# A change to a kernel

A Trainium2 kernel in Tile for eight cores. Each change is traced through the code before it is run; then its result is given, and at the end why.

## The inputs

From the reference program:

~~~python
kernel_name = 'mk_seq_postln_d1_jaxref_r4_73cf97'
~~~

The reference program's inputs, by name, type and shape, before any split over the cores:

~~~text
L0_attn_hidden_states: bfloat16 [2, 1024, 512]
L0_attn_Wq: bfloat16 [512, 2048]
L0_attn_Wk: bfloat16 [512, 2048]
L0_attn_Wv: bfloat16 [512, 2048]
L0_attn_Wo: bfloat16 [2048, 512]
L0_ffn_w_router: bfloat16 [512]
L0_ffn_wq: bfloat16 [512, 2048]
L0_ffn_bq: bfloat16 [2048]
L0_ffn_wk: bfloat16 [512, 1024]
L0_ffn_bk: bfloat16 [1024]
L0_ffn_wv: bfloat16 [512, 1024]
L0_ffn_bv: bfloat16 [1024]
L0_ffn_wo: bfloat16 [2048, 512]
L0_ffn_w_gate: bfloat16 [512, 2048]
L0_ffn_w_up: bfloat16 [512, 2048]
L0_ffn_w_down: bfloat16 [2048, 512]
L0_ffn_ln1_w: bfloat16 [512]
L0_ffn_ln2_w: bfloat16 [512]
~~~

## The kernel

This version passes the check below.

~~~python
import numpy as np
import concourse.bass as bass
from concourse import mybir
BF = mybir.dt.bfloat16
F16 = mybir.dt.float16
F32 = mybir.dt.float32
U32 = mybir.dt.uint32
ACT = mybir.ActivationFunctionType
ALU = mybir.AluOpType
AX = mybir.AxisListType
ALL = ("core_a", "core_b", "hbm")
def input_shard_spec():
    return {
        "L0_attn_Wq": (None, ALL),
        "L0_attn_Wk": (None, ALL),
        "L0_attn_Wv": (None, ALL),
        "L0_ffn_wq": (None, ALL),
        "L0_ffn_bq": (ALL,),
        "L0_ffn_wk": (None, ALL),
        "L0_ffn_bk": (ALL,),
        "L0_ffn_wv": (None, ALL),
        "L0_ffn_bv": (ALL,),
    }
def _tables():
    pos = np.arange(1024, dtype=np.float32)
    inv = (1.0 / 10000.0 ** (np.arange(0, 128, 2, dtype=np.float32) / np.float32(128))).astype(np.float32)
    ang = (pos[:, None] * inv[None, :]).astype(np.float32)
    cs = np.concatenate([np.cos(ang)] * 2 + [np.sin(ang)] * 2, axis=1).reshape(8, 128, 256)
    tok = (np.arange(8)[:, None, None] * 128 + np.arange(128)[None, :, None] + np.array([0, 1024])[None, None, :])
    j = (np.arange(8)[None, :] * 128 + np.arange(128)[:, None])
    thr = np.zeros((8, 128, 8, 128), np.float32)
    for r in range(8):
        i = r * 128 + np.arange(128)
        thr[r] = np.where(j[:, :, None] < i[None, None, :], 1e-37, 0.0)
    return cs.astype(np.float16), tok.astype(np.float16), thr
def kernel(tc, ins, outs):
    import ml_dtypes
    nc = tc.nc
    out = outs[0]
    x = ins["L0_attn_hidden_states"]
    G8 = [list(range(8))]
    SC = 128.0 ** -0.5
    cs_np, tok_np, thr_np = _tables()
    cs_d = nc.inline_tensor(cs_np, name="cs_table")
    tok_d = nc.inline_tensor(tok_np, name="tok_table")
    thr_d = nc.inline_tensor(thr_np.astype(ml_dtypes.bfloat16), name="thr_table")
    eye = np.eye(128, dtype=np.float32)
    eyeb_d = nc.inline_tensor(eye.astype(ml_dtypes.bfloat16), name="eye_bf")
    eyeh_d = nc.inline_tensor(eye.astype(np.float16), name="eye_h")
    eyef_d = nc.inline_tensor(eye, name="eye_f")
    iota_d = nc.inline_tensor(np.broadcast_to(np.arange(128, dtype=np.float32), (128, 128)).copy(), name="iota_f")
    corner = np.zeros((128, 2, 64), np.float32)
    corner[64:, 0, :] = -1e30
    corner[:64, 1, :] = -1e30
    corner_d = nc.inline_tensor(corner.astype(ml_dtypes.bfloat16), name="corner")
    selm = np.zeros((128, 2, 128), np.float16)
    selm[0, 0, :] = 1.0
    selm[1:3, 1, :] = 1.0
    selm_d = nc.inline_tensor(selm, name="selm")
    nc.scalar.preload_act_table_set("natural_log_exp_and_others")
    with tc.sbuf_pool(name="w", bufs=1) as wp, tc.psum_pool(name="ps", bufs=2) as pp:
        pid = nc.sync.partition_id()
        def load(shape, dt, name, src, eng=None):
            t = wp.tile(shape, dt, name=name)
            (eng or nc.sync).dma_start(out=t[:], in_=src)
            return t
        eyeb = load([128, 128], BF, "eyeb", eyeb_d[:, :], nc.scalar)
        xx = wp.tile([128, 8192], BF, name="xx", tag="big")
        x0 = xx[:, 0:4096].rearrange("p (t d) -> p t d", d=512)
        xT0 = xx[:, 4096:8192].rearrange("p (k t) -> p k t", t=1024)
        x0v = x[0, :, :].rearrange("(t p) d -> p t d", p=128)
        nc.sync.dma_start(out=x0[:, 0:2, :], in_=x0v[:, 0:2, :])
        wqkv = [wp.tile([128, 4, 256], BF, name=f"w{nm}_sb") for nm in "qkv"]
        def loadw(i, eng):
            nm = ("L0_attn_Wq", "L0_attn_Wk", "L0_attn_Wv")[i]
            eng.dma_start(out=wqkv[i][:], in_=ins[nm].rearrange("(k p) n -> p k n", p=128))
        loadw(0, nc.scalar)
        loadw(1, nc.scalar)
        nc.sync.dma_start(out=x0[:, 2:4, :], in_=x0v[:, 2:4, :])
        nc.sync.dma_start(out=x0[:, 4:6, :], in_=x0v[:, 4:6, :])
        nc.sync.dma_start(out=x0[:, 6:8, :], in_=x0v[:, 6:8, :])
        loadw(2, nc.scalar)
        cornerb = load([128, 2, 64], BF, "cornerb", corner_d[:, :, :])
        eyeh = load([128, 128], F16, "eyeh", eyeh_d[:, :])
        xr = load([128, 2, 512], BF, "xr", x[:, bass.ds(pid * 128, 128), :].rearrange("b p d -> p b d"))
        cst = load([128, 256], F16, "cst", cs_d[bass.ds(pid, 1), :, :].rearrange("a p d -> (a p) d"))
        tok = load([128, 2], F16, "tok", tok_d[bass.ds(pid, 1), :, :].rearrange("a p d -> (a p) d"))
        wo_sb = wp.tile([128, 16, 512], BF, name="wo_sb")
        thr = load([128, 8, 128], BF, "thr", thr_d[bass.ds(pid, 1), :, :, :].rearrange("a p r d -> (a p) r d"))
        eyef = load([128, 128], F32, "eyef", eyef_d[:, :])
        iota = load([128, 128], F32, "iota", iota_d[:, :])
        selt = load([128, 2, 128], F16, "selt", selm_d[:, :, :])
        wr = load([128, 512], BF, "wr", ins["L0_ffn_w_router"][:].partition_broadcast(128))
        ln_bf = wp.tile([128, 2, 4], BF, name="ln_bf")
        nc.sync.dma_start(out=ln_bf[:, 0, :], in_=ins["L0_ffn_ln1_w"].rearrange("(k p) -> p k", p=128))
        nc.sync.dma_start(out=ln_bf[:, 1, :], in_=ins["L0_ffn_ln2_w"].rearrange("(k p) -> p k", p=128))
        fin_w = wp.tile([128, 4, 512], BF, name="fin_w", tag="t4")
        nc.sync.dma_start(out=fin_w[:, :, 0:256], in_=ins["L0_ffn_wq"].rearrange("(k p) n -> p k n", p=128))
        nc.sync.dma_start(out=fin_w[:, :, 256:384], in_=ins["L0_ffn_wk"].rearrange("(k p) n -> p k n", p=128))
        nc.sync.dma_start(out=fin_w[:, :, 384:512], in_=ins["L0_ffn_wv"].rearrange("(k p) n -> p k n", p=128))
        bias_r = wp.tile([1, 384], BF, name="bias_r")
        nc.sync.dma_start(out=bias_r[:, 0:256], in_=ins["L0_ffn_bq"][:].unsqueeze(0))
        nc.sync.dma_start(out=bias_r[:, 256:384], in_=ins["L0_ffn_bk"][:].unsqueeze(0))
        bv_bf = wp.tile([128, 1], BF, name="bv_bf")
        nc.sync.dma_start(out=bv_bf[:], in_=ins["L0_ffn_bv"].rearrange("(h p) -> p h", p=128))
        fwo_sb = wp.tile([128, 16, 512], BF, name="fwo_sb")
        wg_sb = wp.tile([128, 4, 2048], BF, name="wg_sb")
        wd_sb = wp.tile([128, 16, 512], BF, name="wd_sb")
        def pieces(dst, nm, pat):
            src = ins[nm].rearrange(pat, p=128)
            n = dst.shape[1] // 4
            return [(dst[:, n * i : n * (i + 1), :], src[:, n * i : n * (i + 1), :]) for i in range(4)]
        bulk = pieces(wo_sb, "L0_attn_Wo", "(h p) n -> p h n") + pieces(fwo_sb, "L0_ffn_wo", "(h p) n -> p h n")
        bulk += pieces(wg_sb, "L0_ffn_w_gate", "(k p) n -> p k n") + pieces(wd_sb, "L0_ffn_w_down", "(h p) n -> p h n")
        def load_after(inst, n):
            for _ in range(min(n, len(bulk))):
                dst, src = bulk.pop(0)
                d = nc.sync.dma_start(out=dst, in_=src)
                tc.add_manual_dep(
                    d.ins,
                    inst.ins.name,
                    mybir.DependencyInfo(mybir.DependencyClass.Sync, mybir.DependencyReason.DATA),
                    reason="the weights leave the queues free for the exchanges",
                )
        ones_f = wp.tile([128, 128], F32, name="ones_f")
        nc.gpsimd.memset(ones_f[:], 1.0)
        ones_h = wp.tile([128, 1], F16, name="ones_h")
        nc.gpsimd.memset(ones_h[:], 1.0)
        mean_h = wp.tile([128, 128], F16, name="mean_h")
        nc.gpsimd.memset(mean_h[:], 1.0 / 512.0)
        eps5 = wp.tile([128, 1], F32, name="eps5")
        nc.gpsimd.memset(eps5[:], 1e-5)
        eps6 = wp.tile([128, 1], F32, name="eps6")
        nc.gpsimd.memset(eps6[:], 1e-6)
        ext = wp.tile([128, 2, 128], F16, name="ext")
        nc.gpsimd.memset(ext[:], 0.0)
        nc.gpsimd.tensor_copy(ext[:, :, 0], tok[:])
        ln_f = wp.tile([128, 2, 4], F32, name="ln_f")
        nc.gpsimd.tensor_copy(ln_f[:], ln_bf[:])
        bv_f = wp.tile([128, 1], F32, name="bv_f")
        nc.gpsimd.tensor_copy(bv_f[:], bv_bf[:])
        w7 = wp.tile([128, 4, 896], F16, name="w7")
        lnq = wp.tile([128, 4], F32, name="lnq")
        nc.gpsimd.tensor_scalar_mul(lnq[:], ln_f[:, 0, :], SC)
        for k in range(4):
            nc.gpsimd.tensor_scalar_mul(w7[:, k, 0:256], fin_w[:, k, 0:256], lnq[:, k : k + 1])
            nc.gpsimd.tensor_scalar_mul(w7[:, k, 256:384], fin_w[:, k, 256:384], ln_f[:, 0, k : k + 1])
            nc.gpsimd.tensor_scalar_mul(w7[:, k, 768:896], fin_w[:, k, 384:512], ln_f[:, 0, k : k + 1])
        for k in range(4):
            src = w7[:, k, 0:384].rearrange("p (i u f) -> p i u f", i=3, u=2)
            dst = w7[:, k, 384:768].rearrange("p (i u f) -> p i u f", i=3, u=2)
            nc.gpsimd.tensor_scalar_mul(dst[:, :, 0, :], src[:, :, 1, :], -1.0)
            nc.gpsimd.tensor_copy(dst[:, :, 1, :], src[:, :, 0, :])
        brow = wp.tile([128, 768], F16, name="brow")
        nc.gpsimd.memset(brow[:], 0.0)
        nc.gpsimd.tensor_scalar_mul(brow[0:1, 0:256], bias_r[:, 0:256], SC)
        nc.gpsimd.tensor_copy(brow[0:1, 256:384], bias_r[:, 256:384])
        bs = brow[0:1, 0:384].rearrange("p (i u f) -> p i u f", i=3, u=2)
        bd = brow[0:1, 384:768].rearrange("p (i u f) -> p i u f", i=3, u=2)
        nc.gpsimd.tensor_scalar_mul(bd[:, :, 0, :], bs[:, :, 1, :], -1.0)
        nc.gpsimd.tensor_copy(bd[:, :, 1, :], bs[:, :, 0, :])
        wsum = wp.tile([128, 1], F32, name="wsum")
        xT1 = wp.tile([128, 8, 4, 128], BF, name="xT1")
        rh = [[wp.tile([128, 8, 128], F16, name=f"rh{b}{h}") for h in range(2)] for b in range(2)]
        sall = [wp.tile([128, 8, 1], F32, name=f"sall{b}") for b in range(2)]
        rx = [wp.tile([128, 8, 112], F16, name=f"rx{b}") for b in range(2)]
        hall = [wp.tile([128, 8, 112], F16, name=f"hall{b}") for b in range(2)]
        ra = wp.tile([128, 2, 8, 32], F16, name="ra")
        tall = [wp.tile([128, 8, 512], BF, name=f"tall{b}") for b in range(2)]
        fin_all = wp.tile([128, 2, 512], BF, name="fin_all")
        idx_all = wp.tile([128, 2], F32, name="idx_all")
        def ps(tag, shape, dt=F32):
            return pp.tile(shape, dt, name=f"ps_{tag}", tag=tag)
        shared = [xT1[:], fin_all[:], idx_all[:], ra[:]]
        for b in range(2):
            shared += [rh[b][0][:], rh[b][1][:], sall[b][:], rx[b][:], hall[b][:], tall[b][:]]
        with tc.collective(replica_groups=G8, shared_outs=shared, sems=17) as cc:
            sems = list(cc.sems)
            def allgather(dst, src, pat="R p f -> S p R f", **kw):
                s = sems.pop()
                n = cc.remote_dma_broadcast_einops(dst, src, remote_sem=s, repeat=pat, **kw)
                cc.wait_inc(s, n, acquire=[dst])
            def alltoall(dst, src):
                s = sems.pop()
                n = cc.remote_dma_broadcast_einops(dst, src, remote_sem=s, rearrange="R p S f -> S p R f")
                cc.wait_inc(s, n, acquire=[dst])
            def xpose(t):
                pt = ps("A" if t % 2 else "B", [128, 4, 128], BF)
                for k in range(4):
                    nc.tensor.transpose(pt[:, k, :], x0[:, t, k * 128 : (k + 1) * 128], eyeb[:])
                if t % 2:
                    nc.scalar.activation(xT0[:, :, t * 128 : (t + 1) * 128], pt[:], ACT.Copy)
                else:
                    nc.vector.tensor_copy(xT0[:, :, t * 128 : (t + 1) * 128], pt[:])
            QT = [[wp.tile([128, 1024], F16, name=f"QT{b}{h}", tag=f"QT{h}") for h in range(2)] for b in range(2)]
            KT = [[wp.tile([128, 1024], F16, name=f"KT{b}{h}", tag=f"KT{h}") for h in range(2)] for b in range(2)]
            V = [wp.tile([128, 8, 256], F16, name=f"V{b}") for b in range(2)]
            def xcols(b, k, t0, t1):
                if b == 0:
                    return xT0[:, k, t0 * 128 : t1 * 128]
                return xT1[:, t0:t1, k, :] if t1 - t0 > 1 else xT1[:, t0, k, :]
            def proj(dst, w_sb, b, h, scale, c):
                pq = ps("A", [128, 512])
                for k in range(4):
                    nc.tensor.matmul(pq[:], w_sb[:, k, h * 128 : (h + 1) * 128], xcols(b, k, 4 * c, 4 * c + 4), start=(k == 0), stop=(k == 3))
                nc.scalar.activation(dst[:, c * 512 : (c + 1) * 512], pq[:], ACT.Copy, scale=scale)
            def projV(b, t2):
                pv = ps("A", [128, 2, 256])
                for u in range(2):
                    for k in range(4):
                        t = 2 * t2 + u
                        nc.tensor.matmul(pv[:, u, :], xcols(b, k, t, t + 1), wqkv[2][:, k, :], start=(k == 0), stop=(k == 3))
                nc.scalar.activation(V[b][:, 2 * t2 : 2 * t2 + 2, :], pv[:], ACT.Copy)
            def attn_pair(b, h, i0, av):
                tp = ps("T", [128, 2, 384], F16)
                rng = []
                for i in (i0, i0 + 1):
                    lo, hi = max(0, i - 1), min(7, i + 1)
                    n = hi - lo + 1
                    off = lo - (i - 1)
                    rng.append((i, lo, n, off))
                    s = ps("S", [128, 384])
                    a, e = off * 128, (off + n) * 128
                    nc.tensor.matmul(s[:, a:e], QT[b][h][:, i * 128 : (i + 1) * 128], KT[b][h][:, lo * 128 : (hi + 1) * 128], start=True, stop=False)
                    if n == 3:
                        sv = s[:].rearrange("p (a f) -> p a f", f=64)[:, 0:6:5, :]
                        nc.tensor.matmul(sv, eyeb[:], cornerb[:], start=False, stop=True)
                    elif i == 0:
                        nc.tensor.matmul(s[:, 320:384], eyeb[:], cornerb[:, 1, :], start=False, stop=True)
                    else:
                        nc.tensor.matmul(s[:, 0:64], eyeb[:], cornerb[:, 0, :], start=False, stop=True)
                    nmx = wp.tile([128, 1], F32, name="nmx", bufs=4)
                    nc.vector.tensor_reduce(nmx[:], s[:, a:e], axis=AX.X, op=ALU.max, negate=True)
                    p = wp.tile([128, 384], F16, name="p", bufs=4)
                    sm = wp.tile([128, 1], F32, name="sm", bufs=4)
                    nc.scalar.activation(p[:, a:e], s[:, a:e], ACT.Exp, bias=nmx[:], accum_out=sm[:])
                    rs = wp.tile([128, 1], F32, name="rs", bufs=4)
                    nc.vector.reciprocal(rs[:], sm[:])
                    nc.vector.tensor_scalar_mul(p[:, a:e], p[:, a:e], rs[:])
                    for c in range(n):
                        c0 = (off + c) * 128
                        nc.tensor.transpose(tp[:, i - i0, c0 : c0 + 128], p[:, c0 : c0 + 128], eyeh[:])
                pT = wp.tile([128, 768], F16, name="pT", bufs=3)
                a = rng[0][3] * 128
                e = 384 + (rng[1][3] + rng[1][2]) * 128
                tpf = tp[:].rearrange("p u f -> p (u f)")
                if (i0 // 2) % 2 == 0:
                    nc.vector.tensor_copy(pT[:, a:e], tpf[:, a:e])
                else:
                    nc.scalar.activation(pT[:, a:e], tpf[:, a:e], ACT.Copy)
                for i, lo, n, off in rng:
                    for c in range(n):
                        c0 = (i - i0) * 384 + (off + c) * 128
                        last = nc.tensor.matmul(av[:, (i % 4) * 128 : (i % 4 + 1) * 128], V[b][:, lo + c, h * 128 : (h + 1) * 128], pT[:, c0 : c0 + 128], start=(c == 0), stop=(c == n - 1))
                return last
            def attn_head(b, h, after):
                aT = wp.tile([128, 8, 128], F16, name="aT", bufs=2)
                for half in range(2):
                    av = ps("B", [128, 512])
                    for q in range(2):
                        last = attn_pair(b, h, 4 * half + 2 * q, av)
                        for fn in after[2 * half + q]:
                            fn(last) if fn is L1 or fn is L2 else fn()
                    nc.vector.tensor_copy(aT[:, 4 * half : 4 * half + 4, :], av[:].rearrange("p (a f) -> p a f", f=128))
                alltoall(rh[b][h][:], aT[:])
            def L1(last):
                load_after(last, 1)
            def L2(last):
                load_after(last, 2)
            def Q(b, h, c):
                return lambda: proj(QT[b][h], wqkv[0], b, h, SC, c)
            def K(b, h, c):
                return lambda: proj(KT[b][h], wqkv[1], b, h, 1.0, c)
            def Vp(b, t2):
                return lambda: projV(b, t2)
            z = [wp.tile([128, 512], F16, name=f"z{b}") for b in range(2)]
            cr = [wp.tile([128, 1], F32, name=f"cr{b}") for b in range(2)]
            to = [wp.tile([128, 512], BF, name=f"to{b}") for b in range(2)]
            sc = [wp.tile([128, 1], F32, name=f"sc{b}") for b in range(2)]
            xsT = wp.tile([128, 4, 2, 16], F32, name="xsT")
            hown = wp.tile([128, 2, 112], F16, name="hown")
            qk1 = [wp.tile([128, 3, 128], F16, name=f"qk1{b}") for b in range(2)]
            qk2 = [wp.tile([128, 3, 128], F16, name=f"qk2{b}") for b in range(2)]
            ks0 = wp.tile([128, 128], F16, name="ks0")
            fv = [wp.tile([128, 128], F16, name=f"fv{b}") for b in range(2)]
            Y = [None, None]
            def wo_part(b, h):
                if h == 0:
                    Y[b] = ps("A", [128, 512])
                    nc.tensor.matmul(Y[b][:], eyeb[:], xr[:, b, :], start=True, stop=False)
                for g in range(8):
                    nc.tensor.matmul(Y[b][:], rh[b][h][:, g, :], wo_sb[:, 2 * g + h, :], start=False, stop=(h == 1 and g == 7))
            def score(b):
                y = Y[b]
                st = wp.tile([128, 6], F32, name="st")
                mv = wp.tile([128, 2], F32, name="mv")
                yw = wp.tile([128, 1], F32, name="yw")
                junk = wp.tile([128, 512], BF, name="junk")
                nc.vector.bn_stats(st[:], y[:])
                nc.vector.bn_aggr(mv[:], st[:])
                rstd = wp.tile([128, 1], F32, name="rstd")
                nc.scalar.activation(rstd[:], mv[:, 1:2], ACT.Ln, bias=eps5[:])
                nc.scalar.activation(rstd[:], rstd[:], ACT.Exp, scale=-0.5)
                nc.vector.scalar_tensor_tensor(junk[:], y[:], 1.0, wr[:], ALU.mult, ALU.mult, accum_out=yw[:])
                t0 = wp.tile([128, 1], F32, name="t0")
                nc.vector.tensor_scalar(t0[:], mv[:, 0:1], wsum[:], yw[:], ALU.mult, ALU.subtract)
                nc.vector.scalar_tensor_tensor(sc[b][:], t0[:], -1.0, rstd[:], ALU.mult, ALU.mult)
                allgather(sall[b][:], sc[b][:])
                nmr = wp.tile([128, 1], F32, name="nmr")
                nc.vector.scalar_tensor_tensor(nmr[:], mv[:, 0:1], -1.0, rstd[:], ALU.mult, ALU.mult)
                nc.scalar.activation(z[b][:], y[:], ACT.Identity, bias=nmr[:], scale=rstd[:])
                nc.vector.tensor_copy(ext[:, b, 1:2], sc[b][:])
                nc.vector.tensor_sub(ext[:, b, 2:3], sc[b][:], ext[:, b, 1:2])
                nc.vector.tensor_scalar(cr[b][:], mv[:, 1:2], rstd[:], rstd[:], ALU.mult, ALU.mult)
                nc.scalar.activation(cr[b][:], cr[b][:], ACT.Ln, bias=eps5[:], scale=4.0)
                nc.scalar.activation(cr[b][:], cr[b][:], ACT.Exp, scale=-0.5)
            def plain_rows(b):
                nc.vector.tensor_scalar(to[b][:], z[b][:], cr[b][:], 2.0, ALU.mult, ALU.mult)
                allgather(tall[b][:], to[b][:])
                nc.sync.dma_start(out=out[b, :, :].rearrange("(r p) f -> p r f", p=128), in_=tall[b][:])
            def select(b):
                dg = wp.tile([128, 128], F32, name="dg")
                nc.vector.tensor_scalar_mul(dg[:], eyef[:], sc[b][:])
                srow = ps("B", [128, 128])
                nc.tensor.matmul(srow[:], ones_f[:], dg[:], start=True, stop=True)
                srs = wp.tile([128, 128], F32, name="srs")
                nc.scalar.activation(srs[:], srow[:], ACT.Copy)
                t4 = wp.tile([128, 2048], F16, name="t4", tag="t4")
                gm = t4[:, 0:1024].rearrange("p (r i) -> p r i", i=128)
                gx = t4[:, 1024:1920].rearrange("p (s k c) -> p s k c", s=8, k=7)
                rk = ps("B", [128, 1])
                for r in range(8):
                    nc.vector.scalar_tensor_tensor(gm[:, r, :], srs[:], sall[b][:, r, :], thr[:, r, :], ALU.subtract, ALU.is_lt)
                for r in range(8):
                    nc.tensor.matmul(rk[:], gm[:, r, :], ones_h[:], start=(r == 0), stop=(r == 7))
                rks = wp.tile([128, 1], F32, name="rks")
                nc.vector.tensor_copy(rks[:], rk[:])
                sel = wp.tile([128, 128], F16, name="sel")
                nc.vector.tensor_scalar(sel[:], iota[:], rks[:], None, ALU.is_equal)
                for k0, k1 in ((0, 4), (4, 7)):
                    g = ps("S", [128, 4, 128])
                    for k in range(k0, k1):
                        if k < 4:
                            lhs = z[b][:, k * 128 : (k + 1) * 128]
                        elif k < 6:
                            lhs = cst[:, (k - 4) * 128 : (k - 3) * 128]
                        else:
                            lhs = ext[:, b, :]
                        nc.tensor.matmul(g[:, k - k0, :], lhs, sel[:], start=True, stop=True)
                    gv = g[:, 0 : k1 - k0, :].rearrange("p k (s c) -> p s k c", c=16)
                    if k0 == 0:
                        nc.vector.tensor_copy(gx[:, :, k0:k1, :], gv)
                    else:
                        nc.scalar.activation(gx[:, :, k0:k1, :], gv, ACT.Copy)
                alltoall(rx[b][:], gx.rearrange("p s k c -> p s (k c)"))
            def own_slots(b):
                xs = ps("B", [128, 112])
                for r in range(8):
                    nc.tensor.matmul(xs[:], eyeh[:], rx[b][:, r, :], start=(r == 0), stop=(r == 7))
                nc.vector.tensor_copy(hown[:, b, :], xs[:])
                allgather(hall[b][:], hown[:, b, :])
                nc.scalar.activation(xsT[:, :, b, :], xs[:, 0:64].rearrange("p (k c) -> p k c", c=16), ACT.Copy)
            def slot_attention(b):
                H = hall[b]
                nk = 128 * (b + 1)
                sq = wp.tile([128, 4, 128], F16, name="sq")
                Hk = H[:, :, 0:64].rearrange("p r (k c) -> p k r c", c=16)
                nc.vector.tensor_mul(sq[:].rearrange("p k (r c) -> p k r c", c=16), Hk, Hk)
                hT = wp.tile([128, 4, 128], F16, name="hT")
                eT = wp.tile([128, 128], F16, name="eT")
                nc.vector.tensor_copy(eT[:].rearrange("p (r c) -> p r c", c=16), H[:, :, 96:112])
                nc.vector.tensor_copy(hT[:].rearrange("p k (r c) -> p k r c", c=16), Hk)
                pq = [ps("A", [128, 3, 128]) for _ in range(2)]
                for u in range(2):
                    for i in range(3):
                        col = (3 * u + i) * 128
                        for k in range(4):
                            nc.tensor.matmul(pq[u][:, i, :], w7[:, k, col : col + 128], H[:, :, k * 16 : (k + 1) * 16], start=(i == 0 and k == 0), stop=False)
                ms = ps("B", [128, 129])
                for k in range(4):
                    nc.tensor.matmul(ms[:, 0:128], mean_h[:], sq[:, k, :], start=(k == 0), stop=(k == 3))
                for k in range(4):
                    nc.tensor.matmul(ms[:, 128:129], sq[:, k, :], mean_h[:, 0:1], start=(k == 0), stop=(k == 3))
                lnm = wp.tile([128, 129], F32, name="lnm")
                nc.scalar.activation(lnm[:], ms[:], ACT.Ln, bias=eps6[:])
                inv = wp.tile([128, 128], F16, name="inv")
                nc.scalar.activation(inv[:], lnm[:, 0:128], ACT.Exp, scale=0.5)
                rr = wp.tile([128, 129], F32, name="rr")
                nc.scalar.activation(rr[:], lnm[:], ACT.Exp, scale=-0.5)
                csr = wp.tile([128, 2, 128], F32, name="csr")
                nc.vector.tensor_tensor(
                    csr[:].rearrange("p j (r c) -> p j r c", c=16),
                    H[:, :, 64:96].rearrange("p r (j c) -> p j r c", c=16),
                    rr[:, 0:128].rearrange("p (r c) -> p r c", c=16).unsqueeze(1).broadcast_to([128, 2, 8, 16]),
                    ALU.mult,
                )
                for u in range(2):
                    for i in range(3):
                        col = (3 * u + i) * 128
                        nc.tensor.matmul(pq[u][:, i, :], brow[:, col : col + 128], inv[:], start=False, stop=(i == 2))
                nc.vector.tensor_mul(qk1[b][:], pq[0][:], csr[:, 0:1, :].broadcast_to([128, 3, 128]))
                nc.vector.tensor_mul(qk2[b][:], pq[1][:], csr[:, 1:2, :].broadcast_to([128, 3, 128]))
                if b == 0:
                    nc.vector.tensor_add(ks0[:], qk1[0][:, 2, :], qk2[0][:, 2, :])
                pv = ps("B", [128, 128])
                for k in range(4):
                    nc.tensor.matmul(pv[:], hT[:, k, :], w7[:, k, 768:896], start=(k == 0), stop=(k == 3))
                nc.scalar.activation(fv[b][:], pv[:], ACT.Copy, scale=rr[:, 128:129])
                ok = ps("T", [128, 129])
                nc.tensor.matmul(ok[:, 0:128], selt[:, 0, :], eT[:], start=True, stop=True)
                nc.tensor.matmul(ok[:, 128:129], eT[:], eyeh[:, 0:1], start=True, stop=True)
                okc = wp.tile([128, 1], F32, name="okc")
                nc.vector.tensor_copy(okc[:], ok[:, 128:129])
                mk = wp.tile([128, 128], BF, name="mk")
                nc.vector.tensor_scalar(mk[:], ok[:, 0:128], okc[:], -1e30, ALU.is_gt, ALU.mult)
                ga = wp.tile([128, 8, 2, 16], F16, name="ga")
                av = ps("B", [128, 2, 128])
                for h in range(2):
                    s = ps("S", [128, 256])
                    qs = (qk1[b][:, h, :], qk2[b][:, h, :])
                    if b == 1:
                        for u in range(2):
                            nc.tensor.matmul(s[:, 0:128], qs[u], ks0[:], start=(u == 0), stop=(u == 1))
                    o = b * 128
                    nc.tensor.matmul(s[:, o : o + 128], eyeb[:], mk[:], start=True, stop=False)
                    for u in range(2):
                        for w, kk in enumerate((qk1[b], qk2[b])):
                            nc.tensor.matmul(s[:, o : o + 128], qs[u], kk[:, 2, :], start=False, stop=(u == 1 and w == 1))
                    nmx = wp.tile([128, 1], F32, name="fnmx", bufs=4)
                    nc.vector.tensor_reduce(nmx[:], s[:, 0:nk], axis=AX.X, op=ALU.max, negate=True)
                    p = wp.tile([128, 256], F16, name="fp", bufs=4)
                    sm = wp.tile([128, 1], F32, name="fsm", bufs=4)
                    nc.scalar.activation(p[:, 0:nk], s[:, 0:nk], ACT.Exp, bias=nmx[:], accum_out=sm[:])
                    rs = wp.tile([128, 1], F32, name="frs", bufs=4)
                    nc.vector.reciprocal(rs[:], sm[:])
                    nc.vector.tensor_scalar_mul(p[:, 0:nk], p[:, 0:nk], rs[:])
                    tp = ps("T", [128, 256], F16)
                    for c in range(b + 1):
                        nc.tensor.transpose(tp[:, c * 128 : (c + 1) * 128], p[:, c * 128 : (c + 1) * 128], eyeh[:])
                    pT = wp.tile([128, 256], F16, name="fpT", bufs=4)
                    if h == 0:
                        nc.vector.tensor_copy(pT[:, 0:nk], tp[:, 0:nk])
                    else:
                        nc.scalar.activation(pT[:, 0:nk], tp[:, 0:nk], ACT.Copy)
                    for c in range(b + 1):
                        nc.tensor.matmul(av[:, h, :], fv[c][:], pT[:, c * 128 : (c + 1) * 128], start=(c == 0), stop=(c == b))
                    avv = av[:, h, :].rearrange("p (s c) -> p s c", c=16)
                    if h == 0:
                        nc.vector.tensor_scalar_add(ga[:, :, h, :], avv, bv_f[:])
                    else:
                        nc.scalar.activation(ga[:, :, h, :], avv, ACT.Identity, bias=bv_f[:])
                alltoall(ra[:, b], ga[:].rearrange("p s h c -> p s (h c)"))
            for t in range(4):
                xpose(t)
            for fn in (Q(0, 0, 0), K(0, 0, 0), Vp(0, 0), Vp(0, 1)):
                fn()
            for t in range(4, 8):
                xpose(t)
            pt = ps("T", [128, 4, 128], BF)
            for k in range(4):
                nc.tensor.transpose(pt[:, k, :], xr[:, 1, k * 128 : (k + 1) * 128], eyeb[:])
            xT1o = wp.tile([128, 512], BF, name="xT1o")
            ev = nc.vector.tensor_copy(xT1o[:], pt[:].rearrange("p k t -> p (k t)"))
            allgather(xT1[:].rearrange("p r k t -> p r (k t)"), xT1o[:])
            load_after(ev, 2)
            attn_head(0, 0, [
                [L1, Q(0, 0, 1), K(0, 0, 1), Vp(0, 2)],
                [L1, Vp(0, 3), Q(0, 1, 0)],
                [L2, K(0, 1, 0), Q(0, 1, 1)],
                [L2, K(0, 1, 1)],
            ])
            wu_t = wp.tile([128, 8192], BF, name="wu_t", tag="big")
            wu_sb = wu_t[:].rearrange("p (k n) -> p k n", k=4)
            bulk.extend(pieces(wu_sb, "L0_ffn_w_up", "(k p) n -> p k n"))
            attn_head(0, 1, [
                [L1, Q(1, 0, 0), K(1, 0, 0)],
                [L2, Vp(1, 0), Vp(1, 1)],
                [L1, Q(1, 0, 1), K(1, 0, 1)],
                [L2, Vp(1, 2), Vp(1, 3)],
            ])
            nc.vector.reduce_sum(wsum[:], wr[:], axis=AX.X)
            attn_head(1, 0, [
                [L2, Q(1, 1, 0), K(1, 1, 0)],
                [L2, lambda: wo_part(0, 0)],
                [L2, Q(1, 1, 1), lambda: wo_part(0, 1), lambda: score(0)],
                [L2, K(1, 1, 1)],
            ])
            attn_head(1, 1, [
                [lambda: select(0)],
                [lambda: own_slots(0)],
                [lambda: plain_rows(0)],
                [lambda: slot_attention(0)],
            ])
            wo_part(1, 0)
            wo_part(1, 1)
            score(1)
            select(1)
            own_slots(1)
            ix = ps("T", [16, 2])
            for b in range(2):
                nc.tensor.matmul(ix[:, b : b + 1], hown[:, b, 96:112], eyeh[:, 0:1], start=True, stop=True)
            ixs = wp.tile([16, 2], F32, name="ixs")
            nc.vector.tensor_copy(ixs[:], ix[:])
            slot_attention(1)
            plain_rows(1)
            gs = ps("T", [128, 2, 16])
            nc.tensor.matmul(gs[:], selt[:, 1, :], hown[:, :, 96:112], start=True, stop=True)
            gt = wp.tile([128, 32], F32, name="gt")
            nc.scalar.activation(gt[:], gs[:].rearrange("p b c -> p (b c)"), ACT.Exp, scale=-1.0)
            nc.vector.tensor_scalar_add(gt[:], gt[:], 1.0)
            nc.vector.reciprocal(gt[:], gt[:])
            xg = wp.tile([128, 4, 32], F16, name="xg")
            xsf = xsT[:].rearrange("p k b c -> p k (b c)")
            nc.vector.tensor_add(xg[:], xsf, xsf)
            allgather(idx_all[:], ixs[:], "R p f -> S (R p) f")
            idx_u = wp.tile([128, 2], U32, name="idx_u")
            nc.vector.tensor_copy(idx_u[:], idx_all[:])
            xo = ps("B", [128, 4, 2, 16])
            for k in range(4):
                for hh in range(16):
                    nc.tensor.matmul(xo[:, k], fwo_sb[:, hh, k * 128 : (k + 1) * 128], ra[:, :, hh // 2, (hh % 2) * 16 : (hh % 2 + 1) * 16], start=(hh == 0), stop=(hh == 15))
            xof = xo[:].rearrange("p k b c -> p k (b c)")
            x1 = wp.tile([128, 4, 32], F32, name="x1")
            nc.vector.tensor_add(x1[:], xof, xsf)
            h2 = wp.tile([128, 4, 32], F16, name="h2")
            nc.vector.tensor_mul(h2[:], x1[:], ln_f[:, 1, :].unsqueeze(2).broadcast_to([128, 4, 32]))
            sq2 = wp.tile([128, 4, 32], F16, name="sq2")
            nc.scalar.activation(sq2[:], x1[:], ACT.Square)
            ms2 = ps("T", [128, 32])
            for k in range(4):
                nc.tensor.matmul(ms2[:], mean_h[:], sq2[:, k, :], start=(k == 0), stop=(k == 3))
            rr2 = wp.tile([128, 32], F32, name="rr2")
            nc.scalar.activation(rr2[:], ms2[:], ACT.Ln, bias=eps6[:])
            nc.scalar.activation(rr2[:], rr2[:], ACT.Exp, scale=-0.5)
            rb = rr2[:].unsqueeze(1).broadcast_to([128, 4, 32])
            hm = wp.tile([128, 16, 32], F16, name="hm")
            for q in range(4):
                pg = ps("A", [128, 4, 32])
                pu = ps("S", [128, 4, 32])
                for c in range(4):
                    col = (4 * q + c) * 128
                    for k in range(4):
                        nc.tensor.matmul(pg[:, c, :], wg_sb[:, k, col : col + 128], h2[:, k, :], start=(k == 0), stop=(k == 3))
                    for k in range(4):
                        nc.tensor.matmul(pu[:, c, :], wu_sb[:, k, col : col + 128], h2[:, k, :], start=(k == 0), stop=(k == 3))
                gr = wp.tile([128, 4, 32], F32, name="gr")
                nc.vector.tensor_mul(gr[:], pg[:], rb)
                sg = wp.tile([128, 4, 32], F32, name="sg")
                nc.scalar.activation(sg[:], gr[:], ACT.Silu)
                ur = wp.tile([128, 4, 32], F32, name="ur")
                nc.vector.tensor_mul(ur[:], pu[:], rb)
                nc.vector.tensor_mul(hm[:, 4 * q : 4 * q + 4, :], sg[:], ur[:])
            dn = ps("B", [128, 4, 32])
            for k in range(4):
                for c in range(16):
                    nc.tensor.matmul(dn[:, k, :], wd_sb[:, c, k * 128 : (k + 1) * 128], hm[:, c, :], start=(c == 0), stop=(c == 15))
            nc.scalar.preload_act_table_set("natural_log_exp_and_others")
            gb = gt[:].unsqueeze(1).broadcast_to([128, 4, 32])
            x1m = wp.tile([128, 4, 32], F32, name="x1m")
            nc.vector.tensor_sub(x1m[:], x1[:], xsf)
            f0 = wp.tile([128, 4, 32], F32, name="f0")
            nc.vector.tensor_add(f0[:], x1m[:], dn[:])
            fT = wp.tile([128, 4, 32], F16, name="fT")
            nc.vector.tensor_mul(fT[:], f0[:], gb)
            fp = ps("T", [32, 512])
            for k in range(4):
                nc.tensor.matmul(fp[:, k * 128 : (k + 1) * 128], xg[:, k, :], eyeh[:], start=True, stop=False)
                nc.tensor.matmul(fp[:, k * 128 : (k + 1) * 128], fT[:, k, :], eyeh[:], start=False, stop=True)
            fst = wp.tile([32, 6], F32, name="fst")
            fmv = wp.tile([32, 2], F32, name="fmv")
            nc.vector.bn_stats(fst[:], fp[:])
            nc.vector.bn_aggr(fmv[:], fst[:])
            frs = wp.tile([32, 1], F32, name="frstd")
            nc.scalar.activation(frs[:], fmv[:, 1:2], ACT.Ln, bias=eps5[0:32, :])
            nc.scalar.activation(frs[:], frs[:], ACT.Exp, scale=-0.5)
            fob = wp.tile([32, 512], BF, name="fob")
            nc.vector.tensor_scalar(fob[:], fp[:], fmv[:, 0:1], frs[:], ALU.subtract, ALU.mult)
            allgather(fin_all[:], fob[:], "R (b p) f -> S (R p) b f", sizes={"b": 2, "p": 16})
            of = out[:, :, :].rearrange("b t f -> (b t) f")
            for b in range(2):
                nc.gpsimd.indirect_dma_start(out=of, out_offset=bass.IndirectOffsetOnAxis(ap=idx_u[:, b : b + 1], axis=0), in_=fin_all[:, b, :], in_offset=None)
~~~

## The check

Each version is built for the chip and then run in the instruction-level simulator with its race detector on. The run must end, and the outputs must be finite and agree with the reference within bounds. A version can fail by a data race, a semaphore race, a deadlock, NaN or inf, wrong values, a read of memory that it has not written, or a refusal by the build. The simulator fills memory that was never written with NaN and refuses most reads of bytes that still belong to an earlier tile. Tile gives a tile its slot at its first write; tiles of one tag take their slots in the order in which the code first writes them, while other ready work may be reordered; a deadlock over slots is found when the kernel is built.

## Change 1, to the kernel above

~~~diff
--- before.py
+++ after.py
@@ -122,6 +122,14 @@
                     mybir.DependencyInfo(mybir.DependencyClass.Sync, mybir.DependencyReason.DATA),
                     reason="the weights leave the queues free for the exchanges",
                 )
+        def behind(inst, prev):
+            if prev is not None:
+                tc.add_manual_dep(
+                    inst.ins,
+                    prev.ins.name,
+                    mybir.DependencyInfo(mybir.DependencyClass.NoSync, mybir.DependencyReason.DATA),
+                    reason="issue order",
+                )
         ones_f = wp.tile([128, 128], F32, name="ones_f")
         nc.gpsimd.memset(ones_f[:], 1.0)
         ones_h = wp.tile([128, 1], F16, name="ones_h")
@@ -199,29 +207,37 @@
                 if b == 0:
                     return xT0[:, k, t0 * 128 : t1 * 128]
                 return xT1[:, t0:t1, k, :] if t1 - t0 > 1 else xT1[:, t0, k, :]
-            def proj(dst, w_sb, b, h, scale, c):
+            def proj(dst, w_sb, b, h, scale, c, gate=None):
                 pq = ps("A", [128, 512])
                 for k in range(4):
-                    nc.tensor.matmul(pq[:], w_sb[:, k, h * 128 : (h + 1) * 128], xcols(b, k, 4 * c, 4 * c + 4), start=(k == 0), stop=(k == 3))
+                    m = nc.tensor.matmul(pq[:], w_sb[:, k, h * 128 : (h + 1) * 128], xcols(b, k, 4 * c, 4 * c + 4), start=(k == 0), stop=(k == 3))
+                    if k == 0:
+                        behind(m, gate)
                 nc.scalar.activation(dst[:, c * 512 : (c + 1) * 512], pq[:], ACT.Copy, scale=scale)
-            def projV(b, t2):
+            def projV(b, t2, gate=None):
                 pv = ps("A", [128, 2, 256])
                 for u in range(2):
                     for k in range(4):
                         t = 2 * t2 + u
-                        nc.tensor.matmul(pv[:, u, :], xcols(b, k, t, t + 1), wqkv[2][:, k, :], start=(k == 0), stop=(k == 3))
+                        m = nc.tensor.matmul(pv[:, u, :], xcols(b, k, t, t + 1), wqkv[2][:, k, :], start=(k == 0), stop=(k == 3))
+                        if u == 0 and k == 0:
+                            behind(m, gate)
                 nc.scalar.activation(V[b][:, 2 * t2 : 2 * t2 + 2, :], pv[:], ACT.Copy)
-            def attn_pair(b, h, i0, av):
-                tp = ps("T", [128, 2, 384], F16)
-                rng = []
+            class Pair:
+                pass
+            def front(b, h, i0):
+                o = Pair()
+                o.b, o.h, o.i0, o.rng, o.p = b, h, i0, [], []
                 for i in (i0, i0 + 1):
                     lo, hi = max(0, i - 1), min(7, i + 1)
                     n = hi - lo + 1
                     off = lo - (i - 1)
-                    rng.append((i, lo, n, off))
+                    o.rng.append((i, lo, n, off))
                     s = ps("S", [128, 384])
                     a, e = off * 128, (off + n) * 128
-                    nc.tensor.matmul(s[:, a:e], QT[b][h][:, i * 128 : (i + 1) * 128], KT[b][h][:, lo * 128 : (hi + 1) * 128], start=True, stop=False)
+                    m = nc.tensor.matmul(s[:, a:e], QT[b][h][:, i * 128 : (i + 1) * 128], KT[b][h][:, lo * 128 : (hi + 1) * 128], start=True, stop=False)
+                    if i == i0:
+                        o.first = m
                     if n == 3:
                         sv = s[:].rearrange("p (a f) -> p a f", f=64)[:, 0:6:5, :]
                         nc.tensor.matmul(sv, eyeb[:], cornerb[:], start=False, stop=True)
@@ -230,49 +246,40 @@
                     else:
                         nc.tensor.matmul(s[:, 0:64], eyeb[:], cornerb[:, 0, :], start=False, stop=True)
                     nmx = wp.tile([128, 1], F32, name="nmx", bufs=4)
-                    nc.vector.tensor_reduce(nmx[:], s[:, a:e], axis=AX.X, op=ALU.max, negate=True)
+                    o.max = nc.vector.tensor_reduce(nmx[:], s[:, a:e], axis=AX.X, op=ALU.max, negate=True)
                     p = wp.tile([128, 384], F16, name="p", bufs=4)
                     sm = wp.tile([128, 1], F32, name="sm", bufs=4)
                     nc.scalar.activation(p[:, a:e], s[:, a:e], ACT.Exp, bias=nmx[:], accum_out=sm[:])
                     rs = wp.tile([128, 1], F32, name="rs", bufs=4)
                     nc.vector.reciprocal(rs[:], sm[:])
                     nc.vector.tensor_scalar_mul(p[:, a:e], p[:, a:e], rs[:])
+                    o.p.append(p)
+                return o
+            def back(o, av):
+                b, h, i0 = o.b, o.h, o.i0
+                tp = ps("T", [128, 2, 384], F16)
+                for (i, lo, n, off), p in zip(o.rng, o.p):
                     for c in range(n):
                         c0 = (off + c) * 128
                         nc.tensor.transpose(tp[:, i - i0, c0 : c0 + 128], p[:, c0 : c0 + 128], eyeh[:])
                 pT = wp.tile([128, 768], F16, name="pT", bufs=3)
-                a = rng[0][3] * 128
-                e = 384 + (rng[1][3] + rng[1][2]) * 128
+                a = o.rng[0][3] * 128
+                e = 384 + (o.rng[1][3] + o.rng[1][2]) * 128
                 tpf = tp[:].rearrange("p u f -> p (u f)")
                 if (i0 // 2) % 2 == 0:
                     nc.vector.tensor_copy(pT[:, a:e], tpf[:, a:e])
                 else:
                     nc.scalar.activation(pT[:, a:e], tpf[:, a:e], ACT.Copy)
-                for i, lo, n, off in rng:
+                for i, lo, n, off in o.rng:
                     for c in range(n):
                         c0 = (i - i0) * 384 + (off + c) * 128
-                        last = nc.tensor.matmul(av[:, (i % 4) * 128 : (i % 4 + 1) * 128], V[b][:, lo + c, h * 128 : (h + 1) * 128], pT[:, c0 : c0 + 128], start=(c == 0), stop=(c == n - 1))
-                return last
-            def attn_head(b, h, after):
-                aT = wp.tile([128, 8, 128], F16, name="aT", bufs=2)
-                for half in range(2):
-                    av = ps("B", [128, 512])
-                    for q in range(2):
-                        last = attn_pair(b, h, 4 * half + 2 * q, av)
-                        for fn in after[2 * half + q]:
-                            fn(last) if fn is L1 or fn is L2 else fn()
-                    nc.vector.tensor_copy(aT[:, 4 * half : 4 * half + 4, :], av[:].rearrange("p (a f) -> p a f", f=128))
-                alltoall(rh[b][h][:], aT[:])
-            def L1(last):
-                load_after(last, 1)
-            def L2(last):
-                load_after(last, 2)
+                        o.last = nc.tensor.matmul(av[:, (i % 4) * 128 : (i % 4 + 1) * 128], V[b][:, lo + c, h * 128 : (h + 1) * 128], pT[:, c0 : c0 + 128], start=(c == 0), stop=(c == n - 1))
             def Q(b, h, c):
-                return lambda: proj(QT[b][h], wqkv[0], b, h, SC, c)
+                return lambda o: proj(QT[b][h], wqkv[0], b, h, SC, c, o and o.first)
             def K(b, h, c):
-                return lambda: proj(KT[b][h], wqkv[1], b, h, 1.0, c)
+                return lambda o: proj(KT[b][h], wqkv[1], b, h, 1.0, c, o and o.first)
             def Vp(b, t2):
-                return lambda: projV(b, t2)
+                return lambda o: projV(b, t2, o and o.first)
             z = [wp.tile([128, 512], F16, name=f"z{b}") for b in range(2)]
             cr = [wp.tile([128, 1], F32, name=f"cr{b}") for b in range(2)]
             to = [wp.tile([128, 512], BF, name=f"to{b}") for b in range(2)]
@@ -284,12 +291,15 @@
             ks0 = wp.tile([128, 128], F16, name="ks0")
             fv = [wp.tile([128, 128], F16, name=f"fv{b}") for b in range(2)]
             Y = [None, None]
-            def wo_part(b, h):
+            def wo_part(b, h, gate=None):
                 if h == 0:
                     Y[b] = ps("A", [128, 512])
                     nc.tensor.matmul(Y[b][:], eyeb[:], xr[:, b, :], start=True, stop=False)
                 for g in range(8):
-                    nc.tensor.matmul(Y[b][:], rh[b][h][:, g, :], wo_sb[:, 2 * g + h, :], start=False, stop=(h == 1 and g == 7))
+                    m = nc.tensor.matmul(Y[b][:], rh[b][h][:, g, :], wo_sb[:, 2 * g + h, :], start=False, stop=(h == 1 and g == 7))
+                    if g == 0:
+                        behind(m, gate)
+                return m
             def score(b):
                 y = Y[b]
                 st = wp.tile([128, 6], F32, name="st")
@@ -318,11 +328,12 @@
                 nc.vector.tensor_scalar(to[b][:], z[b][:], cr[b][:], 2.0, ALU.mult, ALU.mult)
                 allgather(tall[b][:], to[b][:])
                 nc.sync.dma_start(out=out[b, :, :].rearrange("(r p) f -> p r f", p=128), in_=tall[b][:])
-            def select(b):
+            def select(b, gate_pe=None, gate_dve=None):
                 dg = wp.tile([128, 128], F32, name="dg")
                 nc.vector.tensor_scalar_mul(dg[:], eyef[:], sc[b][:])
                 srow = ps("B", [128, 128])
-                nc.tensor.matmul(srow[:], ones_f[:], dg[:], start=True, stop=True)
+                m = nc.tensor.matmul(srow[:], ones_f[:], dg[:], start=True, stop=True)
+                behind(m, gate_pe)
                 srs = wp.tile([128, 128], F32, name="srs")
                 nc.scalar.activation(srs[:], srow[:], ACT.Copy)
                 t4 = wp.tile([128, 2048], F16, name="t4", tag="t4")
@@ -330,7 +341,9 @@
                 gx = t4[:, 1024:1920].rearrange("p (s k c) -> p s k c", s=8, k=7)
                 rk = ps("B", [128, 1])
                 for r in range(8):
-                    nc.vector.scalar_tensor_tensor(gm[:, r, :], srs[:], sall[b][:, r, :], thr[:, r, :], ALU.subtract, ALU.is_lt)
+                    m = nc.vector.scalar_tensor_tensor(gm[:, r, :], srs[:], sall[b][:, r, :], thr[:, r, :], ALU.subtract, ALU.is_lt)
+                    if r == 0:
+                        behind(m, gate_dve)
                 for r in range(8):
                     nc.tensor.matmul(rk[:], gm[:, r, :], ones_h[:], start=(r == 0), stop=(r == 7))
                 rks = wp.tile([128, 1], F32, name="rks")
@@ -353,19 +366,22 @@
                     else:
                         nc.scalar.activation(gx[:, :, k0:k1, :], gv, ACT.Copy)
                 alltoall(rx[b][:], gx.rearrange("p s k c -> p s (k c)"))
-            def own_slots(b):
+            def own_slots(b, gate=None):
                 xs = ps("B", [128, 112])
                 for r in range(8):
-                    nc.tensor.matmul(xs[:], eyeh[:], rx[b][:, r, :], start=(r == 0), stop=(r == 7))
+                    m = nc.tensor.matmul(xs[:], eyeh[:], rx[b][:, r, :], start=(r == 0), stop=(r == 7))
+                    if r == 0:
+                        behind(m, gate)
                 nc.vector.tensor_copy(hown[:, b, :], xs[:])
                 allgather(hall[b][:], hown[:, b, :])
                 nc.scalar.activation(xsT[:, :, b, :], xs[:, 0:64].rearrange("p (k c) -> p k c", c=16), ACT.Copy)
-            def slot_attention(b):
+            def slot_attention(b, gate_pe=None, gate_dve=None):
                 H = hall[b]
                 nk = 128 * (b + 1)
                 sq = wp.tile([128, 4, 128], F16, name="sq")
                 Hk = H[:, :, 0:64].rearrange("p r (k c) -> p k r c", c=16)
-                nc.vector.tensor_mul(sq[:].rearrange("p k (r c) -> p k r c", c=16), Hk, Hk)
+                m = nc.vector.tensor_mul(sq[:].rearrange("p k (r c) -> p k r c", c=16), Hk, Hk)
+                behind(m, gate_dve)
                 hT = wp.tile([128, 4, 128], F16, name="hT")
                 eT = wp.tile([128, 128], F16, name="eT")
                 nc.vector.tensor_copy(eT[:].rearrange("p (r c) -> p r c", c=16), H[:, :, 96:112])
@@ -375,7 +391,9 @@
                     for i in range(3):
                         col = (3 * u + i) * 128
                         for k in range(4):
-                            nc.tensor.matmul(pq[u][:, i, :], w7[:, k, col : col + 128], H[:, :, k * 16 : (k + 1) * 16], start=(i == 0 and k == 0), stop=False)
+                            m = nc.tensor.matmul(pq[u][:, i, :], w7[:, k, col : col + 128], H[:, :, k * 16 : (k + 1) * 16], start=(i == 0 and k == 0), stop=False)
+                            if u == 0 and i == 0 and k == 0:
+                                behind(m, gate_pe)
                 ms = ps("B", [128, 129])
                 for k in range(4):
                     nc.tensor.matmul(ms[:, 0:128], mean_h[:], sq[:, k, :], start=(k == 0), stop=(k == 3))
@@ -453,7 +471,7 @@
             for t in range(4):
                 xpose(t)
             for fn in (Q(0, 0, 0), K(0, 0, 0), Vp(0, 0), Vp(0, 1)):
-                fn()
+                fn(None)
             for t in range(4, 8):
                 xpose(t)
             pt = ps("T", [128, 4, 128], BF)
@@ -463,37 +481,57 @@
             ev = nc.vector.tensor_copy(xT1o[:], pt[:].rearrange("p k t -> p (k t)"))
             allgather(xT1[:].rearrange("p r k t -> p r (k t)"), xT1o[:])
             load_after(ev, 2)
-            attn_head(0, 0, [
-                [L1, Q(0, 0, 1), K(0, 0, 1), Vp(0, 2)],
-                [L1, Vp(0, 3), Q(0, 1, 0)],
-                [L2, K(0, 1, 0), Q(0, 1, 1)],
-                [L2, K(0, 1, 1)],
-            ])
-            wu_t = wp.tile([128, 8192], BF, name="wu_t", tag="big")
-            wu_sb = wu_t[:].rearrange("p (k n) -> p k n", k=4)
-            bulk.extend(pieces(wu_sb, "L0_ffn_w_up", "(k p) n -> p k n"))
-            attn_head(0, 1, [
-                [L1, Q(1, 0, 0), K(1, 0, 0)],
-                [L2, Vp(1, 0), Vp(1, 1)],
-                [L1, Q(1, 0, 1), K(1, 0, 1)],
-                [L2, Vp(1, 2), Vp(1, 3)],
-            ])
-            nc.vector.reduce_sum(wsum[:], wr[:], axis=AX.X)
-            attn_head(1, 0, [
-                [L2, Q(1, 1, 0), K(1, 1, 0)],
-                [L2, lambda: wo_part(0, 0)],
-                [L2, Q(1, 1, 1), lambda: wo_part(0, 1), lambda: score(0)],
-                [L2, K(1, 1, 1)],
-            ])
-            attn_head(1, 1, [
-                [lambda: select(0)],
-                [lambda: own_slots(0)],
-                [lambda: plain_rows(0)],
-                [lambda: slot_attention(0)],
-            ])
-            wo_part(1, 0)
-            wo_part(1, 1)
+            slots = [(b, h, i0) for b in range(2) for h in range(2) for i0 in (0, 2, 4, 6)]
+            fill = [
+                [Q(0, 0, 1), K(0, 0, 1), Vp(0, 2)],
+                [Vp(0, 3), Q(0, 1, 0)],
+                [K(0, 1, 0)],
+                [Q(0, 1, 1)],
+                [K(0, 1, 1), Q(1, 0, 0)],
+                [K(1, 0, 0), Vp(1, 0)],
+                [Vp(1, 1)],
+                [Q(1, 0, 1)],
+                [K(1, 0, 1), Vp(1, 2)],
+                [Vp(1, 3), Q(1, 1, 0)],
+                [K(1, 1, 0), lambda o: wo_part(0, 0, o.first)],
+                [lambda o: wo_part(0, 1, o.first), lambda o: score(0)],
+                [Q(1, 1, 1), K(1, 1, 1)],
+                [lambda o: select(0, o.first, o.max)],
+                [lambda o: wo_part(1, 0, o.first)],
+                [lambda o: own_slots(0, o.first)],
+            ]
+            nload = [2, 2, 2, 2, 2, 2, 1, 0, 2, 2, 1, 0, 0, 0, 0, 0]
+            nxt = front(*slots[0])
+            for n, (b, h, i0) in enumerate(slots):
+                cur = nxt
+                if i0 == 0:
+                    aT = wp.tile([128, 8, 128], F16, name="aT", bufs=2)
+                if i0 % 4 == 0:
+                    av = ps("B", [128, 512])
+                if n == 0:
+                    for fn in fill[0]:
+                        fn(cur)
+                if n < 15:
+                    nxt = front(*slots[n + 1])
+                back(cur, av)
+                if n > 0:
+                    for fn in fill[n]:
+                        fn(cur)
+                if n == 4:
+                    wu_t = wp.tile([128, 8192], BF, name="wu_t", tag="big")
+                    wu_sb = wu_t[:].rearrange("p (k n) -> p k n", k=4)
+                    bulk.extend(pieces(wu_sb, "L0_ffn_w_up", "(k p) n -> p k n"))
+                    nc.vector.reduce_sum(wsum[:], wr[:], axis=AX.X)
+                load_after(cur.last, nload[n])
+                if i0 % 4 == 2:
+                    q4 = (i0 // 4) * 4
+                    nc.vector.tensor_copy(aT[:, q4 : q4 + 4, :], av[:].rearrange("p (a f) -> p a f", f=128))
+                if i0 == 6:
+                    alltoall(rh[b][h][:], aT[:])
+            assert not bulk
+            wo_last = wo_part(1, 1)
             score(1)
+            slot_attention(0, wo_last)
             select(1)
             own_slots(1)
             ix = ps("T", [16, 2])
@@ -502,6 +540,7 @@
             ixs = wp.tile([16, 2], F32, name="ixs")
             nc.vector.tensor_copy(ixs[:], ix[:])
             slot_attention(1)
+            plain_rows(0)
             plain_rows(1)
             gs = ps("T", [128, 2, 16])
             nc.tensor.matmul(gs[:], selt[:, 1, :], hown[:, :, 96:112], start=True, stop=True)
~~~

### Trace

1. The hunks in order.
- `behind(inst, prev)`: adds a NoSync edge; touches no buffer.
- `proj`/`projV`: take a `gate` for the first matmul; PSUM tag A, QT/KT/V.
- `attn_pair` is split into `front` (scores, softmax; tag S, `nmx`, `p`, `sm`, `rs`) and `back` (transposes on tag T, `pT`, AV on tag B).
- `attn_head`, `L1` and `L2` are removed; `Q`/`K`/`Vp` now take `o`.
- `wo_part`, `select`, `own_slots`, `slot_attention`: gates only; tags A, B, S, T.
- The driver: 16 `slots`, a `fill` table, an `nload` table, `front` one slot ahead of `back`. `wu_t` (tag "big") and `wsum` move to n == 4.
- The tail: `slot_attention(0, wo_last)` after `score(1)`; `plain_rows(0)` after `slot_attention(1)`.

2. `behind` and the gates. Can an edge point forward and close a cycle? In `fill[n]`, `fn(cur)` passes `cur.first`, a matmul of `front(slots[n])`, emitted one trip earlier (before the loop for n = 0). `o.max` at n = 13 is a reduce of the same `front`. `wo_last` is emitted before `slot_attention(0, wo_last)`. Each edge joins two instructions of one engine and points backward in program order. The four initial calls use `fn(None)`, and `o and o.first` gives None. No cycle comes from the gates.

3. Rotating buffers. `front(n+1)` is emitted before `back(n)`, so two pairs of `p` are live: 2 + 2 = 4, and `p` has `bufs=4`. `front(n+2)` comes after `back(n)`, whose transposes are the last readers of the oldest two. `nmx`, `sm` and `rs` die inside `front`. Tag S has two banks; each tile is released by its own Exp, which needs nothing from its own pair's `back`. No slot cycle here.

4. Tag B. At n = 13 `av` holds one of two banks while `select(0)` uses `srow` and then `rk`. `srow` is released by the copy to `srs`, so `rk` can take that bank while `av` stays. At n = 15 `xs` needs one bank beside `av`. Both fit. Tag A: `Y[0]` lives from n = 10 to `score(0)` at n = 11, and `Y[1]` from n = 14 to `score(1)`; the other bank serves Q and K at n = 12. `slot_attention(0)` takes both A banks only after `score(1)` is emitted. This closes.

5. The load counts. `bulk` starts with 16 pieces and gains 4 at n = 4, making 20. `load_after(ev, 2)` takes 2; `nload` sums to 6·2 + 1 + 0 + 2 + 2 + 1 = 18. The total is 20, so `assert not bulk` holds. Before n = 4 ten pieces are taken, so the list never runs short before the extension. `wo_sb` is complete after n = 0, ahead of `wo_part(0, 0, o.first)` at n = 10.

6. Tag "big". `wu_t` needs the last reader of `xT0` behind it. Those readers are Q, K and Vp of batch 0; the last is `K(0, 1, 1)` in `fill[4]`, emitted before the n == 4 block. The order fits.

7. Who writes Q and K before each `front`? `front` for i0 reads `KT[b][h][:, lo * 128 : (hi + 1) * 128]` with `hi = min(7, i + 1)`, and `K(b, h, c)` writes columns c·512 to c·512 + 511.
- `front(slots[0])`, (0,0,0): i = 0, 1, columns 0:384. `K(0, 0, 0)` ran earlier. Good.
- n = 0: `fill[0]` runs before the next `front` because of `if n == 0`, so `K(0, 0, 1)` precedes `front(slots[1])`. That front has i = 3, hi = 4, columns 256:640. Good.
- n = 1, 2: fronts (0,0,4) and (0,0,6) read halves already written.
- n = 3: `front(slots[4])`, (0,1,0), reads columns 0:384 of KT01, written by `K(0, 1, 0)` in `fill[2]`; `Q(0, 1, 0)` came in `fill[1]`. Good.
- n = 4: `front(slots[5])` is (0,1,2). For i = 3, lo = 2, hi = 4, so the matmul reads KT01 columns 256:640. Columns 512:640 belong to c = 1. Which instruction writes them?

8. `K(0, 1, 1)` is in `fill[4]`. At n = 4 the body runs `nxt = front(*slots[n + 1])`, then `back(cur, av)`, then `if n > 0: for fn in fill[n]`. The write is therefore emitted after the read. The tracking follows program order: the read has no producer for columns 512:640, and the later write becomes a write-after-read that must wait for it. Could the scheduler swap them? That dependency forbids it. In the earlier version `K(0, 0, 1)`-style fills of head (0,1) all ended inside head (0,0), so this read was covered there.

9. What do those bytes hold? KT01 has tag `KT1`, and KT11 is the other tile of that tag, first written later at n = 10. KT01 is the first occupant, and the only write so far covers columns 0:512. So 128 columns on all 128 partitions are memory nobody wrote. The stationary QT01 columns for i = 3 are fine. If the read went through, the score block for key block 4 would be NaN.

10. The same lag recurs. At n = 8 `front(slots[9])`, (1,0,2), reads KT10 columns up to 640 while `K(1, 0, 1)` is in `fill[8]`, after it; that slot earlier held KT00, so the bytes are another tile's. At n = 12 `front(slots[13])`, (1,1,2), precedes `K(1, 1, 1)` in `fill[12]`. Q halves are in time: `Q(0, 1, 1)` in `fill[3]` is before front (0,1,4) at n = 5, and `Q(1, 1, 1)` in `fill[12]` is before front (1,1,4) at n = 13.

11. Values of V: `back` of (1,0,2) at n = 9 reads V blocks 1 to 4, and `Vp(1, 2)` is in `fill[8]`, in time. `back` of (1,0,4) at n = 10 needs block 6, from `Vp(1, 3)` in `fill[9]`. These close.

12. The tail. `slot_attention(0)` writes `ks0` and `fv[0]` before `slot_attention(1)` reads them. Semaphore uses are 1 + 4 + 2 + 2 + 2 + 2 + 2 + 1 + 1 = 17, matching `sems=17`. Nothing new there.

13. Weighing: the premature read of KT01 columns 512:640 at n = 4 is certain on every schedule and comes first; the later two repeat it, with stale tile bytes in the middle case. The forecast is a failure by reading memory never written.

Verdict before the run: it reads memory that it has not written, or goes out of bounds (chance of passing: 3 in 100).

### Result

The version read memory that it had not written, or went out of bounds.

~~~text
concourse.bass_interp.WorkerFailure: Worker process crashed during simulation: 1 (exit code 1), 2 (exit code 1), 3 (exit code 1), 4 (exit code 1), 5 (exit code 1), 6 (exit code 1), 7 (exit code 1), 8 (exit code 1)
Worker 1 raised RuntimeError: Attempt to read data for sbuf tensor KT01_223 (id: 62) accessed memory that's partially uninitialized
(The other workers' errors are in this exception's `raised`, and on stderr.)
~~~

## Trying a fix

Steps 7 to 9 found this: `KT01` in the message is the KT01 whose columns 512:640 `front(slots[5])` reads before `fill[4]` writes them. Step 10's repeats, `K(1, 0, 1)` and `K(1, 1, 1)`, lag alike. Each of the three K halves must move up one `fill` row.

~~~diff
--- before.py
+++ after.py
@@ -487,14 +487,14 @@
                 [Vp(0, 3), Q(0, 1, 0)],
                 [K(0, 1, 0)],
-                [Q(0, 1, 1)],
-                [K(0, 1, 1), Q(1, 0, 0)],
+                [K(0, 1, 1), Q(0, 1, 1)],
+                [Q(1, 0, 0)],
                 [K(1, 0, 0), Vp(1, 0)],
                 [Vp(1, 1)],
-                [Q(1, 0, 1)],
-                [K(1, 0, 1), Vp(1, 2)],
+                [K(1, 0, 1), Q(1, 0, 1)],
+                [Vp(1, 2)],
                 [Vp(1, 3), Q(1, 1, 0)],
                 [K(1, 1, 0), lambda o: wo_part(0, 0, o.first)],
-                [lambda o: wo_part(0, 1, o.first), lambda o: score(0)],
-                [Q(1, 1, 1), K(1, 1, 1)],
+                [K(1, 1, 1), lambda o: wo_part(0, 1, o.first), lambda o: score(0)],
+                [Q(1, 1, 1)],
                 [lambda o: select(0, o.first, o.max)],
                 [lambda o: wo_part(1, 0, o.first)],
~~~

The writes now stand in `fill[3]`, `fill[7]` and `fill[11]`, before fronts 5, 9 and 13. Every other Q, K and V half already precedes its reader. At n = 11 the K tile takes the tag A bank beside `Y[0]`; its Exp-free evacuation needs nothing from `score(0)`, so no cycle forms. Load and semaphore counts stay 20 and 17. A fault in the rearranged tail, never reached by the failing run, is the remaining risk. Chance of passing: 88 in 100.

The patched version passed the check.

The run confirms that the three moves together pass; no run tested the `K(1, 0, 1)` or `K(1, 1, 1)` move alone, and the patched version was not run on a chip. The patch cures the fault: each score matmul now has its keys written first. The front-ahead loop and gates stay. What it gives up is filler in trips 4, 8 and 12, which each lose one projection to the trip before.

## Why change 1 failed

The check demands that bytes be written before they are read, and the dependence follows the order in which the code emits them, so a later write waits for the read. Before the change, `attn_head` finished each head's K projections before that head's first read of the second half: inside the head before, or, for head (0,0), in its first list. A chip would be harmed as well: it would multiply whatever bytes lie there.

The trace in hindsight. The forecast was right, and steps 7 to 9 decided it. Step 8's clause about the earlier version holds: there `K(0, 1, 1)` ended inside head (0,0), though the label `K(0, 0, 1)` names another head's half; likewise `K(1, 0, 1)` ended inside head (0,1) and `K(1, 1, 1)` inside head (1,0). Step 13 is incomplete where it puts stale tile bytes in the middle case alone: `KT11` shares the tag `KT1` with `KT01`, so the last case would meet an earlier tile's bytes too. The failing run stopped at the first read and did not show the two later reads of step 10; the patched version has neither.

To carry over. When a loop is changed to emit the next iteration's reads before the current iteration's filler writes, check for each read every column it touches, and that the writer of each is emitted before the read, in an earlier trip or, as `fill[0]` is, ahead of the read in the same trip; here a neighbour window crossed the half at column 512.
